# A change to a kernel

A Trainium2 kernel in raw Bass. Each change is traced through the code before it is run; then its result is given, and at the end why.

## The inputs

From the reference program:

~~~python
kernel_name = 'mk_metaformer_d2_conv_nchw128_0a6681'
~~~

The reference program's inputs, by name, type and shape:

~~~text
x: float32 [2, 128, 64, 64]
L0_conv_b1_offw: float32 [2, 128, 1, 1]
L0_conv_b1_offb: float32 [2]
L0_conv_b1_modw: float32 [1, 128, 1, 1]
L0_conv_b1_modb: float32 [1]
L0_conv_b1_regw: float32 [256, 128, 1, 1]
L0_conv_b1_gng: float32 [256]
L0_conv_b1_gnb: float32 [256]
L0_conv_b2_offw: float32 [2, 128, 1, 1]
L0_conv_b2_offb: float32 [2]
L0_conv_b2_modw: float32 [1, 128, 1, 1]
L0_conv_b2_modb: float32 [1]
L0_conv_b2_regw: float32 [256, 128, 1, 1]
L0_conv_b2_gng: float32 [256]
L0_conv_b2_gnb: float32 [256]
L0_conv_b3_offw: float32 [18, 128, 3, 3]
L0_conv_b3_offb: float32 [18]
L0_conv_b3_modw: float32 [9, 128, 3, 3]
L0_conv_b3_modb: float32 [9]
L0_conv_b3_regw: float32 [256, 128, 3, 3]
L0_conv_b3_gng: float32 [256]
L0_conv_b3_gnb: float32 [256]
L0_conv_b4_offw: float32 [98, 128, 7, 7]
L0_conv_b4_offb: float32 [98]
L0_conv_b4_modw: float32 [49, 128, 7, 7]
L0_conv_b4_modb: float32 [49]
L0_conv_b4_regw: float32 [256, 128, 7, 7]
L0_conv_b4_gng: float32 [256]
L0_conv_b4_gnb: float32 [256]
L0_conv_pool_w: float32 [256, 128, 1, 1]
L0_conv_pool_gng: float32 [256]
L0_conv_pool_gnb: float32 [256]
L0_conv_fuse_w: float32 [128, 1280, 1, 1]
L0_conv_fuse_gng: float32 [128]
L0_conv_fuse_gnb: float32 [128]
L0_ffn_router_w: float32 [128, 8]
L0_ffn_router_b: float32 [8]
L0_ffn_expert_w: float32 [8, 128, 128]
L0_ffn_expert_b: float32 [8, 128]
L1_conv_in_proj_w: float32 [512, 128]
L1_conv_dwconv_w: float32 [512, 1, 5, 5]
L1_conv_conv1d_w: float32 [256, 1, 4]
L1_conv_conv1d_b: float32 [256]
L1_conv_x_proj_w: float32 [40, 256]
L1_conv_dt_proj_w: float32 [256, 8]
L1_conv_dt_proj_b: float32 [256]
L1_conv_A_log: float32 [256, 16]
L1_conv_D: float32 [256]
L1_conv_out_proj_w: float32 [128, 256]
L1_conv_ca_fc1_w: float32 [16, 256]
L1_conv_ca_fc2_w: float32 [256, 16]
L1_conv_sa_conv_w: float32 [1, 2, 7]
L1_ffn_gate_w: float32 [64, 128]
L1_ffn_gate_b: float32 [64]
L1_ffn_weight1: float32 [64, 129, 512]
L1_ffn_weight2: float32 [64, 513, 128]
~~~

## The kernel

This version passes the check below. Parts that the changes do not touch are left out, as marked.

~~~python
from contextlib import ExitStack
import numpy as np
import concourse.bass as bass
from concourse import mybir
ALU = mybir.AluOpType
ACT = mybir.ActivationFunctionType
F32 = mybir.dt.float32
I32 = mybir.dt.int32
AX_X = mybir.AxisListType.X
P = 128
B = 2
H = W = 64
# ... lines 13 to 15 left out
TILES = N // TILE
TPG = 4
GROUPS = TILES // TPG
# ... lines 19 to 24 left out
TAPS = sum(TAPS_OF)
# ... lines 26 to 34 left out
    def __init__(self, eng, sem, base=0):
        self.eng, self.sem, self.base, self.n = eng, sem, base, 0
# ... lines 37 to 49 left out
    def sb(name, shape, dt=F32):
        return ctx.enter_context(nc.sbuf_tensor(f"{tag}_{name}", shape, dt))
    def pb(name, shape, dt=F32):
        return ctx.enter_context(nc.psum_tensor(f"{tag}_{name}", shape, dt))
    def sem(name):
        held.append(nc.alloc_semaphore(f"{tag}_{name}"))
        return held[-1]
# ... lines 57 to 59 left out
        _, _, sem = tools(nc, ctx, "id")
# ... lines 61 to 69 left out
def layer_norm(nc, tag, ident, x_dram, tok_sb, eps, chan_at=None):
    with ExitStack() as ctx:
        sb, pb, sem = tools(nc, ctx, tag)
# ... lines 73 to 83 left out
        turned = sem("turned")
# ... lines 85 to 96 left out
        def _(sp):
            for s in range(2):
                sp.dma_start(x_in[s][:], x_dram[0, :, s * SPAN:(s + 1) * SPAN]).then_inc(loaded[s], 16)
            for b in range(B):
                with sp.Fori(0, GPB // 2 - (1 if b == 0 else 0)) as i:
                    for s in range(2):
                        gl = 2 * i + s + (2 if b == 0 else 0)
                        g = b * GPB + gl
                        sp.wait_ge(turned, g - 1)
                        sp.dma_start(x_in[s][:], x_dram[b, :, bass.ds(gl * SPAN, SPAN)]).then_inc(loaded[s], 16)
        @block.tensor
        def _(pe):
            pe.sem_inc(back, 2)
            def turn(g, s):
# ... lines 111 to 114 left out
                last.then_inc(turned, 1)
# ... lines 116 to 133 left out
        def _(dve):
            nc.vector.memset(eps_sb[:], eps).then_inc(eps_set, 1)
            dve.sem_inc(tok_free, 2)
            with dve.Fori(0, GROUPS // 2) as i:
                for s in range(2):
                    g = 2 * i + s
                    own = Tally(dve, steps, g * PER)
                    dve.wait_ge(turned, g + 1)
# ... lines 142 to 164 left out
        def _(pool):
# ... lines 166 to 168 left out
            with pool.Fori(0, GROUPS // 2) as i:
                for s in range(2):
                    g = 2 * i + s
                    pool.wait_ge(normed, g + 1)
                    nc.gpsimd.tensor_copy(tok_sb[:, bass.ds(g * TPG, TPG), :], nrm[s][:]).then_inc(kept, 1)
            pool.wait_ge(kept, 2 + GROUPS)
        @block.scalar
        def _(act):
# ... lines 177 to 181 left out
            def put_back(b, gl, s):
# ... lines 183 to 186 left out
                src = chan_ps[s][:]
                if len(dest.shape) == 3:
                    src = src.rearrange("p (r c) -> p r c", c=dest.shape[2])
                nc.scalar.activation(dest, src, ACT.Copy).then_inc(chan_free, 1)
# ... lines 191 to 203 left out
def table_writer(sp, table, tok, written):
    quads = table.rearrange("(b y x) (v h c) -> b y x v h c", b=B, y=QSIDE, v=2, h=2)
    count = [0]
    def put(dst, src):
        sp.dma_start(dst, src).then_inc(written, 16)
# ... lines 209 to 219 left out
    def image(b):
        for r in range(2):
            src = tok[r * W:(r + 1) * W, b * (TILES // B):(b + 1) * (TILES // B), :]
            for v in range(2):
                for h in range(2):
                    dst = quads[b, 1 + r - v:r - v + H:2, 1 - h:1 - h + W, v, h]
                    put(dst.rearrange("t x c -> x t c"), src)
# ... lines 227 to 231 left out
def image_norm(nc, ident, d, table, t):
    x_dram, eps = d["x"], 1e-6
    with ExitStack() as ctx:
        sb, pb, sem = tools(nc, ctx, "ln0")
# ... lines 236 to 248 left out
        turned = sem("turned")
# ... lines 250 to 277 left out
        def _(pe):
            pe.sem_inc(back, 2)
            def turn(g, s):
# ... lines 281 to 284 left out
                last.then_inc(turned, 1)
# ... lines 286 to 301 left out
        def _(dve):
            nc.vector.memset(eps_sb[:], eps).then_inc(eps_set, 1)
            dve.sem_inc(tok_free, 2)
            with dve.Fori(0, GROUPS // 2) as i:
                for s in range(2):
                    g = 2 * i + s
                    own = Tally(dve, steps, g * PER)
                    dve.wait_ge(turned, g + 1)
# ... lines 310 to 330 left out
        def _(pool):
# ... lines 332 to 334 left out
            with pool.Fori(0, GROUPS // 2) as i:
                for s in range(2):
                    g = 2 * i + s
                    pool.wait_ge(normed, g + 1)
                    nc.gpsimd.tensor_copy(t.tok[:, bass.ds(g * TPG, TPG), :], nrm[s][:]).then_inc(kept, 1)
            pool.wait_ge(kept, 2 + GROUPS)
        @block.scalar
        def _(act):
            def load(b, gl, s):
                at = slice(gl * SPAN, (gl + 1) * SPAN) if isinstance(gl, int) else bass.ds(gl * SPAN, SPAN)
# ... lines 345 to 352 left out
            def put_back(b, gl, s, ahead):
# ... lines 354 to 356 left out
                dest = t.xpad[:, b, bass.ds(gl * (SPAN // W) + HALO, SPAN // W), HALO:HALO + W]
                nc.scalar.activation(dest, chan_ps[s][:].rearrange("p (r c) -> p r c", c=W),
                                     ACT.Copy).then_inc(chan_free, 1)
# ... lines 360 to 373 left out
SLOTS = 4
def deformable(nc, ident, table, t, xp_dram, tap_w, y_dram, stats_sb, mean_sb):
    assert TAPS % SLOTS == 0
    UPS = TAPS // SLOTS
    LOOPS = {2: 6, 2 + 6 * SLOTS: 5}
    SORT_AT = (53, 6 * SLOTS + 1)
    STAGE_AT = (6 * SLOTS + 1, 54)
    COUNT_LATE_AT = {1: 1, 6 * SLOTS + 1: 2, 11 * SLOTS + 1: 3}
# ... lines 382 to 387 left out
    VT = TPG // 2
    AT = TPG - VT
    LAG = 2
    ROWS = SPAN // W
    with ExitStack() as ctx:
        sb, pb, sem = tools(nc, ctx, "df")
        ow_sb, bias_sb, base_sb, row_sb = t.ow, t.bias, t.base, t.row
        corners = [t.corners[:, s] for s in range(SLOTS)]
        rows = [sb(f"rows{s}", [P, TPG], I32) for s in range(SLOTS)]
        sampled = [sb(f"sampled{s}", [P, TPG, P]) for s in range(2)]
        tapw = [sb(f"tapw{s}", [P, O]) for s in range(2)]
# ... lines 399 to 404 stand in the diff
        total = sb("total", [P, B])
        patch = sb("patch", [P, KMAX, HALF_ROWS * W])
        raw = sb("raw", [P, TPG, 3, TAPS])
        pos = sb("pos", [P, TPG, 2, TAPS])
        flo = sb("flo", [P, TPG, 2, TAPS])
        flo_i = sb("flo_i", [P, TPG, 2, TAPS], I32)
# ... lines 411 to 432 left out
        index_ready = sem("index_ready")
        weight_ready = sem("weight_ready")
        steps = sem("steps")
        tap_loaded = [sem(f"tap_loaded{s}") for s in range(2)]
        listed = sem("listed")
# ... lines 438 to 443 stand in the diff
        summed = sem("summed")
        turned = sem("turned")
        operand = sem("operand")
        multiplied = sem("multiplied")
        acc_free = sem("acc_free")
# ... lines 449 to 454 left out
        def group_loop(eng, unit, after=lambda g, ring, tap: None):
            for g in range(GROUPS):
                ring = g % 2
                tap = 0
                while tap < TAPS:
                    rounds = LOOPS.get(tap, 0)
                    if rounds:
                        with eng.Fori(0, rounds) as i:
                            for j in range(SLOTS):
                                u = tap + j
                                unit(g, ring, i + (g * UPS + u // SLOTS), i * SLOTS + u, u % SLOTS, u % 2)
                    else:
                        unit(g, ring, g * UPS + tap // SLOTS, tap, tap % SLOTS, tap % 2)
                    tap += max(1, rounds * SLOTS)
                    after(g, ring, tap - 1)
        @block.sync
        def _(sp):
            _, image = table_writer(sp, table, t.tok, t.written)
            def load_strip(b, gl):
                row = slice(gl * ROWS, gl * ROWS + STRIP_ROWS) if isinstance(gl, int) else bass.ds(gl * ROWS, STRIP_ROWS)
                sp.dma_start(strip[:], xp_dram[:, b, row, :]).then_inc(strip_loaded, 16)
            def load_tap(g, tap, pair):
                sp.wait_ge(multiplied, g * TAPS + tap + 3)
                at = slice(tap, tap + 1) if isinstance(tap, int) else bass.ds(tap, 1)
                sp.dma_start(tapw[pair][:].unsqueeze(1), tap_w[:, at, :]).then_inc(tap_loaded[pair], 16)
            def store(b, gl, br):
                at = slice(gl * SPAN, (gl + 1) * SPAN) if isinstance(gl, int) else bass.ds(gl * SPAN, SPAN)
# ... lines 482 to 487 left out
            def serve(b, gl, nb, ngl):
# ... lines 489 to 493 left out
                for rounds in (LOOPS[tap], LOOPS[tap + SLOTS * LOOPS[tap]]):
                    with sp.Fori(0, rounds) as i:
                        for j in range(SLOTS):
                            load_tap(g, i * SLOTS + (tap + j), (tap + j) % 2)
                    tap += rounds * SLOTS
# ... lines 499 to 526 left out
        def _(pool):
            def unit(g, ring, use, tap, slot, pair):
                n = g * TAPS + tap
                pool.wait_ge(summed, n + 1)
                pool.wait_ge(listed, n + 1)
                pool.sem_inc(fetch, 1)
                for j in range(TPG):
                    nc.gpsimd.indirect_dma_start(
                        corners[slot][:, j].rearrange("p v c -> p (v c)"), None, table,
                        bass.IndirectOffsetOnAxis(ap=rows[slot][:, j:j + 1], axis=0)).then_inc(gathered[slot], 16)
# ... lines 537 to 539 left out
        def _(dve):
            def place_weights(g, ring):
                if g > 0:
                    dve.wait_ge(weighed_v, 2 * g * TAPS)
                nc.vector.tensor_copy(weight_ps[:, 0:TAPS * VT * 4].rearrange("p (k w) -> p k w", w=VT * 4),
                                      weight_sb[:, bass.ds(ring, 1), :, 0:VT, :]
                                      .rearrange("p o k j c -> p (o k) (j c)")).then_inc(weight_placed, 1)
            def unit(g, ring, use, tap, slot, pair):
                n = g * TAPS + tap
                if isinstance(tap, int) and tap == 0:
                    place_weights(g, ring)
# ... lines 551 to 557 stand in the diff
                nc.vector.tensor_tensor(part_ps[:, 0:VT], corners[slot][:, 0:VT, 2:4, :], w[:, :, 2:4, :],
                                        ALU.mult).then_inc(weighed_v, 1)
                dve.wait_ge(weighed_v, 2 * (n + 1))
                dve.wait_ge(weighed_a, 4 * AT * (n + 1))
                left = corners[slot][:, :, 0, :]
                nc.vector.tensor_tensor(left, left, part_ps[:, :, 0, :], ALU.add).then_inc(paired, 1)
                nc.vector.tensor_tensor(part_ps[:, :, 1, :], corners[slot][:, :, 1, :], part_ps[:, :, 1, :],
                                        ALU.add).then_inc(paired, 1)
# ... lines 566 to 571 stand in the diff
                for h in range(HALVES):
                    nc.vector.bn_stats(stats_sb[:, br, h, bass.ds((g + 1) * 6, 6)],
                                       y_sb[br][:, h, :]).then_inc(y_counted, 1)
            def positions(c):
                own = Tally(dve, steps, c * PER)
                v = nc.vector
                def wide(ap):
                    return ap.unsqueeze(1).broadcast_to([P, TPG, TAPS])
                rows_of = row_sb[:, bass.ds(c * TPG, TPG)].unsqueeze(2).broadcast_to([P, TPG, TAPS])
# ... lines 581 to 593 left out
            def indices(c, ring):
                own = Tally(dve, steps, c * PER + PER_POSITION)
                v = nc.vector
                first_of = first_sb[:, bass.ds(c, 1)].unsqueeze(2).broadcast_to([P, TPG, TAPS])
# ... lines 598 to 607 left out
                v.tensor_tensor(index_sb[:, bass.ds(ring, 1)].rearrange("p o k j -> p (o j) k"),
                                rowi[:], first_of, ALU.add).then_inc(index_ready, 1)
# ... lines 610 to 623 left out
            def weights(c, ring):
                own = Tally(dve, steps, c * PER + PER_POSITION + PER_INDEX + PER_FACTOR)
                v = nc.vector
                for k, (m, f) in enumerate(((m_lo, pos), (m_lo, frac), (m_hi, pos), (m_hi, frac))):
                    dst = weight_sb[:, bass.ds(ring, 1), :, :, k].rearrange("p o k j -> p (o j) k")
                    own.done(v.tensor_tensor(dst, m[:], f[:, :, 1, :], ALU.mult))
                own.settle()
                assert own.n == 4, own.n
                dve.sem_inc(weight_ready, 1)
            def after(g, ring, tap):
# ... lines 634 to 641 left out
                if tap == INDEX_AT:
                    indices(g + 1, 1 - ring)
                if tap == FACTOR_AT:
                    factors(g + 1)
                if tap == WEIGHT_AT:
                    weights(g + 1, 1 - ring)
# ... lines 648 to 658 left out
                nc.vector.tensor_reduce(total[:, b:b + 1], t.xpad[:, b, HALO:HALO + H, HALO:HALO + W],
                                        mybir.AxisListType.XY, ALU.add).then_inc(reduced, 1)
            dve.wait_ge(reduced, B)
            nc.vector.tensor_scalar(mean_sb[:], total[:], 1.0 / L, None, ALU.mult).then_inc(averaged, 1)
            dve.wait_ge(loaded, 16 * OFFSET_LOADS)
            positions(0)
# ... lines 665 to 670 stand in the diff
            for late in range(1, len(BRANCHES)):
                count(GROUPS - 1, late)
            dve.wait_ge(y_counted, HALVES * ((GROUPS + 2) * len(BRANCHES) - 2) + 1)
        @block.tensor
        def _(pe):
            pe.sem_inc(turned, 2)
            pe.sem_inc(multiplied, 4)
            def convolve(c, half, part, parts):
                work = [None, *conv_taps]
                share = -(-len(work) // parts)
                for tap in work[part * share:(part + 1) * share]:
# ... lines 682 to 703 left out
            def turn(g, tap, pair):
                n = g * TAPS + tap
                pe.wait_ge(operand, n + 1)
                pe.wait_ge(summed, n + SLOTS + 1)
# ... lines 708 to 710 left out
                t.then_inc(turned, 1)
            def multiply(g, tap, pair, use, first=False, last=False, br=0):
                n = g * TAPS + tap
                pe.wait_ge(tap_loaded[pair], (use + 1) * 16)
# ... lines 715 to 728 left out
            for g in range(GROUPS):
                for tap in range(TAPS):
# ... lines 731 to 739 left out
                        known(g, tap - LAG)
                    elif g > 0:
                        known(g - 1, TAPS + tap - LAG)
            for tap in range(TAPS - LAG, TAPS):
                known(GROUPS - 1, tap)
# ... lines 745 to 754 stand in the diff
                row = half * (STRIP_ROWS - HALF_ROWS)
                for kx in shifts:
                    nc.scalar.activation(patch[:, kx].rearrange("p (r c) -> p r c", c=W),
                                         strip[:, row:row + HALF_ROWS, kx:kx + W], ACT.Copy).then_inc(patched, 1)
                if half == 1 and shifts[-1] == KMAX - 1:
                    act.wait_ge(patched, 2 * KMAX * (c + 1))
                    act.sem_inc(strip_free, 1)
            def sort(c, half):
# ... lines 763 to 766 left out
                for j in (2 * half, 2 * half + 1):
                    src, dst = conv_ps[:, j % 2], raw[:, j]
                    nc.scalar.activation(dst[:, :, 0:k4], src[:, 0:c3].rearrange("p (a k) -> p a k", a=3),
                                         ACT.Copy).then_inc(sorted_out, 1)
                    nc.scalar.activation(dst[:, :, k4:k4 + k3], src[:, c3:c1].rearrange("p (a k) -> p a k", a=3),
                                         ACT.Copy).then_inc(sorted_out, 1)
                    nc.scalar.activation(dst[:, :, TAPS - 2:TAPS], src[:, c1:c1 + 6].rearrange("p (k a) -> p a k", k=2),
                                         ACT.Copy).then_inc(sorted_out, 1)
                if half == 1:
# ... lines 776 to 799 stand in the diff
                act.wait_ge(turned, n + 3)
                nc.scalar.activation(turned_sb[pair][:], turn_ps[pair][:], ACT.Copy).then_inc(operand, 1)
            def copy_out(g, br):
                done = g * len(BRANCHES) + br
                act.wait_ge(multiplied, g * TAPS + LAST_TAP[br] + 5)
                act.wait_ge(y_free, done + 1 + len(BRANCHES))
                act.wait_ge(y_counted, counted_before(g, br))
                nc.scalar.activation(y_sb[br][:], acc_ps[:], ACT.Copy).then_inc(acc_free, 1)
            def counted_before(g, br):
                return HALVES * ((g + 1) * len(BRANCHES) + br - 1) + 1
            def finish(g, step):
                copy_out(g, len(BRANCHES) - 3 + step)
                operands(g, TAPS - LAG + step, step)
# ... lines 813 to 819 stand in the diff
                if isinstance(tap, int) and tap - LAG - 1 in LAST_TAP:
                    copy_out(g, LAST_TAP.index(tap - LAG - 1))
                operands(g, tap - LAG, pair)
            def after(g, ring, tap):
                for half, c in ((1, g + 1), (0, g + 2)):
                    if c < GROUPS and tap == SORT_AT[half]:
# ... lines 826 to 831 left out
                if tap == STAGE_AT[0]:
                    stage(g + 2, 0)
                shift = 2 * (tap - STAGE_AT[1])
                if 0 <= shift < KMAX:
                    stage(g + 2, 1, range(shift, min(shift + 2, KMAX)))
            stage(0, 0)
# ... lines 838 to 846 stand in the diff
                finish(GROUPS - 1, step)
EPS_GN = 1e-5
SLOTS_IN = len(BRANCHES) + 1
COLS_GN = B * SLOTS_IN * HALVES
def group_moments(nc, tag, average, mean, var, gamma, beta, scale, shift, cols, eps):
    with ExitStack() as ctx:
        sb, pb, sem = tools(nc, ctx, tag)
# ... lines 854 to 877 left out
        def _(dve):
# ... lines 879 to 893 left out
            own.done(nc.vector.tensor_tensor(scale[:], rstd[:], gamma[:], ALU.mult))
            own.settle()
            own.done(nc.vector.tensor_tensor(apart[:], gmean[:], scale[:], ALU.mult))
# ... lines 897 to 900 left out
def mix_tokens(nc, d, ident, fused, scale_f, shift_f, x_dram, out_dram, norm_sb):
    E = EXPERTS
    RING = 6
    with ExitStack() as ctx:
        sb, pb, sem = tools(nc, ctx, "mx")
# ... lines 906 to 933 left out
        share = sb("share", [P, TPG, 2])
# ... lines 935 to 984 left out
        def _(sp):
# ... lines 986 to 993 left out
            for dst, src in ((expert_w, d["expert_w"]), (router_w, d["router_w"]), (number, d["expert_number"])):
                sp.dma_start(dst[:], src).then_inc(loaded, 16)
# ... lines 996 to 1015 left out
        def _(pe):
# ... lines 1017 to 1044 left out
            def turn_back1(g):
# ... lines 1046 to 1048 left out
                elif g >= 1:
# ... lines 1050 to 1117 left out
        def _(act):
            act.wait_ge(cleared, 3)
            def activate(g):
                f = fused[:, cols(g)]
                nc.scalar.activation(f, f, ACT.Relu, bias=shift_f[:, g // GPB:g // GPB + 1],
                                     scale=scale_f[:, g // GPB:g // GPB + 1]).then_inc(active, 1)
            def keep_xn(g):
# ... lines 1125 to 1127 left out
                nc.scalar.activation(xn[g % 2][:], chan_ps[:], ACT.Copy).then_inc(xn_kept, 1)
            def keep_gate(g):
# ... lines 1130 to 1132 left out
                nc.scalar.activation(gate_t[:], small_ps[0:TPG * E, P:2 * P], ACT.Copy).then_inc(gate_kept, 1)
            def keep_norm(g):
                act.wait_ge(back2, g + 1)
                nc.scalar.activation(norm_sb[:, cols(g)], chan_ps[:], ACT.Copy).then_inc(norm_kept, 1)
# ... lines 1137 to 1164 left out
        def _(dve):
# ... lines 1166 to 1171 left out
            def every(ap):
                return ap.unsqueeze(2).broadcast_to([P, TPG, E])
            def weigh(g, j):
                t = g * TPG + j
                dve.wait_ge(gated, g + 1)
                dve.wait_ge(experted, t + 1)
                if t >= 2:
                    dve.wait_ge(accumulated, t - 1)
                v.tensor_tensor(product[j % 2][:], expert_ps[j % 2][:],
                                gate[g % 2][:, j, :].unsqueeze(2).broadcast_to([P, E, P]),
                                ALU.mult).then_inc(weighed, 1)
# ... lines 1183 to 1222 left out
            def shift(g):
                dve.wait_ge(routed, g + 1)
                own.done(v.tensor_tensor(logit[:], small_ps[:, 0:TPG * E].rearrange("p (j e) -> p j e", e=E),
                                         router_b[:].unsqueeze(1).broadcast_to([P, TPG, E]), ALU.add))
# ... lines 1227 to 1250 left out
            def choose_two(g):
                mine = gate[g % 2]
                own.done(v.tensor_tensor(share[:], top[:, :, 0:2],
                                         peak[:].unsqueeze(2).broadcast_to([P, TPG, 2]), ALU.mult))
                numbers = number[:].unsqueeze(1).broadcast_to([P, TPG, E])
# ... lines 1256 to 1261 left out
                own.done(v.tensor_tensor(mine[:], mine[:], every(share[:, :, 0]), ALU.mult))
                own.done(v.tensor_tensor(pick[:], pick[:], every(share[:, :, 1]), ALU.mult))
# ... lines 1264 to 1268 left out
            for i in rounds():
                if real(i):
                    weigh(i, 0)
                if real(i - 1):
                    spread2(i - 1)
                if real(i):
                    weigh(i, 1)
# ... lines 1276 to 1279 left out
                if real(i):
                    weigh(i, 2)
                if real(i + 1):
                    rank(i + 1)
                if real(i):
                    weigh(i, 3)
# ... lines 1286 to 1293 left out
def fuse(nc, d, ident, y_dram, stats_sb, mean_sb, x_dram, out_dram, norm_sb):
    with ExitStack() as ctx:
        sb, pb, sem = tools(nc, ctx, "fu")
# ... lines 1297 to 1306 left out
        scale = sb("scale", [P, COLS_GN])
# ... lines 1308 to 1317 left out
        def column(b, slot, h):
            return (b * SLOTS_IN + slot) * HALVES + h
        with ExitStack() as c2:
# ... lines 1321 to 1328 left out
            def _(sp):
                for dst, src in ((average, "average16"), (average_f, "average8"), (pool_w, "pool_w"),
                                 (fuse_w, "fuse_w"), (gamma, "gn_gamma"), (beta, "gn_beta"),
                                 (gamma_f, "fuse_gamma"), (beta_f, "fuse_beta")):
                    sp.dma_start(dst[:], d[src]).then_inc(loaded, 16)
# ... lines 1334 to 1358 left out
        group_moments(nc, "gm", average, mean, var, gamma, beta, scale, shift, COLS_GN, EPS_GN)
        TERMS = len(BRANCHES) * HALVES
        with ExitStack() as c2:
# ... lines 1362 to 1375 left out
            def _(sp):
                sp.sem_inc(multiplied, 2)
                for b in range(B):
                    with sp.Fori(0, GPB // 2) as i:
                        for s in range(2):
# ... lines 1381 to 1383 left out
                            for t in range(TERMS):
                                br, h = t // HALVES, t % HALVES
                                sp.dma_start(y_in[s][t][:], y_dram[br][b, h, :, bass.ds(gl * SPAN, SPAN)])\
                                    .then_inc(loaded[s], 16)
            @block.scalar
            def _(act):
                for b in range(B):
                    for h in range(HALVES):
                        c, n = column(b, SLOTS_IN - 1, h), b * HALVES + h
                        nc.scalar.activation(pooled[:, n:n + 1], mean[:, c:c + 1], ACT.Relu, bias=shift[:, c:c + 1],
                                             scale=scale[:, c:c + 1]).then_inc(pool_ready, 1)
                act.wait_ge(part, 1)
                nc.scalar.activation(pooled_part[:], part_ps[:, 0:B], ACT.Copy).then_inc(part_kept, 1)
                act.wait_ge(part_kept, 1)
                act.sem_inc(fused_done, 2)
                for b in range(B):
                    with act.Fori(0, GPB // 2) as i:
                        for s in range(2):
# ... lines 1402 to 1404 left out
                            for t in range(TERMS):
                                c = column(b, t // HALVES, t % HALVES)
                                nc.scalar.activation(y_in[s][t][:], y_in[s][t][:], ACT.Relu,
                                                     bias=shift[:, c:c + 1], scale=scale[:, c:c + 1])\
                                    .then_inc(active, 1)
                            act.wait_ge(multiplied, g + 3)
                            nc.scalar.activation(fused[:, bass.ds(g * SPAN, SPAN)], fuse_ps[s][:], ACT.Identity,
# ... lines 1412 to 1429 left out
            def _(dve):
                with dve.Fori(0, GROUPS) as g:
                    dve.wait_ge(fused_done, g + 3)
                    nc.vector.bn_stats(stats_f[:, bass.ds(g, 1), :].rearrange("p g k -> p (g k)"),
                                       fused[:, bass.ds(g * SPAN, SPAN)]).then_inc(counted, 1)
# ... lines 1435 to 1444 left out
class SampleTiles:
    def __init__(self, nc, ctx):
        sb, _, sem = tools(nc, ctx, "st")
        self.xpad = sb("xpad", [P, B, PADDED, PADDED])[:]
        self.corners = sb("corners", [P, SLOTS, TPG, 4, P])
# ... lines 1450 to 1473 left out
SPATIAL = 7
PE_TAPS = 8
POOL_TAPS = 7
def project_and_filter(nc, d, ident, norm_sb, u_dram, total_sb, peak_sb, ztotal_sb, zpeak_sb):
# ... lines 1478 to 1489 left out
    with ExitStack() as ctx:
        sb, pb, sem = tools(nc, ctx, "dw")
# ... lines 1492 to 1513 left out
        turned = sem("turned")
# ... lines 1515 to 1556 left out
        def _(pe):
# ... lines 1558 to 1576 left out
            def turn(m):
# ... lines 1578 to 1586 left out
                ins.then_inc(turned, 1)
# ... lines 1588 to 1598 left out
        def _(act):
            act.wait_ge(loaded, 32)
            act.wait_ge(cleared, 2)
            def diagonal(blk):
                if blk >= 2:
                    act.wait_ge(conv_done, (blk - 1) * GROUPS)
                for k, (ky, kx) in enumerate(pe_taps):
                    t = ky * DWK + kx
                    nc.scalar.activation(diag[blk % 2][:, k, :], ident[:], ACT.Copy,
                                         scale=dw_w[:, blk, t:t + 1]).then_inc(diagonals, 1)
            def place(m):
# ... lines 1610 to 1613 left out
                nc.scalar.activation(padded[m // GPB % 2][:, DWH + c * ROWS:DWH + (c + 1) * ROWS, DWH:DWH + W],
                                     image(proj_ps[m % 2]), ACT.Copy).then_inc(placed, 1)
            def scale(m):
                act.wait_ge(placed, needs_rows(m))
                for k, tap in enumerate(pool_taps):
# ... lines 1619 to 1621 left out
                    nc.scalar.activation(image(scaled[i % RING]), rows_at(m, *tap), ACT.Copy,
                                         scale=weight(m, tap)).then_inc(scaled_done, 1)
            def add_up(m):
# ... lines 1625 to 1627 left out
                if not is_z(m):
                    act.wait_ge(filtered, m + 1)
                    nc.scalar.activation(junk[m % 2][:], u[m % 4][:], ACT.Copy,
                                         accum_out=total_sb[:, blk, b, c:c + 1]).then_inc(totalled, 1)
                    return
                act.wait_ge(turned, m + 1 - CHUNKS // 2)
                for j in range(TPG):
                    at = b * (TILES // B) + c * TPG + j
                    ins = nc.scalar.activation(junk[m % 2][:, j * P:(j + 1) * P], turn_ps[m % 2][:, j, :], ACT.Copy,
# ... lines 1637 to 1641 left out
            for m in range(CHUNKS):
# ... lines 1643 to 1646 left out
                scale(m)
# ... lines 1648 to 1699 left out
def attention(nc, d, ident, total_sb, peak_sb, ztotal_sb, zpeak_sb, conv1_sb, zs_dram, gate_dram):
    RED = DI // 16
    with ExitStack() as ctx:
        sb, pb, sem = tools(nc, ctx, "at")
# ... lines 1704 to 1709 left out
        both = sb("both", [RED, B])
# ... lines 1711 to 1713 left out
        rows = sb("rows", [TILES, 2, P])
# ... lines 1715 to 1736 left out
        def _(sp):
            for dst, src in ((fc1, d["fc1"]), (fc2, d["fc2"]), (conv1_w, d["conv1_w"]),
                             (spatial_w, d["spatial_w"].partition_broadcast(TILES))):
                sp.dma_start(dst[:], src).then_inc(loaded, 16)
# ... lines 1741 to 1745 left out
            for k in range(2):
                for b in range(B):
                    t0 = b * (TILES // B)
                    sp.dma_start(zs_dram[k, b, half:half + L].rearrange("(t p) -> t p", p=P),
                                 rows[t0:t0 + TILES // B, k, :]).then_inc(written, 16)
            sp.wait_ge(written, 16 * (2 + 2 * B))
            for k in range(2):
                for b in range(B):
                    t0 = b * (TILES // B)
                    at = zs_dram[k, b]
                    src = bass.AP(tensor=at.tensor, offset=at.offset, ap=[[P, TILES // B], [1, P + SPATIAL - 1]])
                    sp.dma_start(window[t0:t0 + TILES // B, k, :], src).then_inc(windowed, 16)
# ... lines 1758 to 1777 left out
        def _(act):
            act.wait_ge(zturned, 2)
            for k in range(2):
                nc.scalar.activation(rows[:, k, :], ps[2 + k][0:TILES, 0:P], ACT.Copy).then_inc(rows_done, 1)
# ... lines 1782 to 1790 left out
        def _(dve):
# ... lines 1792 to 1812 left out
            for n in range(2 * SPATIAL):
                k, tap = n // SPATIAL, n % SPATIAL
                src = window[:, k, tap:tap + P]
                if n == 0:
                    v.tensor_scalar(acc[:], src, spatial_w[:, 0:1], None, ALU.mult).then_inc(summed, 1)
                else:
                    dve.wait_ge(summed, n)
                    v.scalar_tensor_tensor(out=acc[:], in0=src, scalar=spatial_w[:, n:n + 1], in1=acc[:],
                                           op0=ALU.mult, op1=ALU.add).then_inc(summed, 1)
            own.settle()
def causal(nc, tag, d, b, u_dram, conv1_sb, xs_sb):
    with ExitStack() as ctx:
        sb, _, sem = tools(nc, ctx, tag)
# ... lines 1826 to 1833 left out
        LP = L // PARTS
# ... lines 1835 to 1841 left out
        def _(dve):
# ... lines 1843 to 1846 left out
            for h in range(HALVES):
                dve.wait_ge(loaded[h], 32 if h == 0 else 16)
                for k in range(CONV1):
                    for q in range(PARTS):
                        src = u[h][:, q * LP + k:q * LP + k + LP]
                        dst = xs_sb[:, h, q * LP:(q + 1) * LP]
                        w = conv1_sb[:, h, b, k:k + 1]
                        if k == 0:
                            ins = nc.vector.tensor_scalar(dst, src, w, None, ALU.mult)
                        else:
                            dve.wait_ge(steps, n - PARTS + 1)
                            ins = nc.vector.scalar_tensor_tensor(out=dst, in0=src, scalar=w, in1=dst,
# ... lines 1859 to 1869 left out
def step_sizes(nc, tag, d, b, ident, xs_sb, delta_sb, dut_sb, bt_sb, c_dram):
# ... lines 1871 to 1873 left out
    with ExitStack() as ctx:
        sb, pb, sem = tools(nc, ctx, tag)
# ... lines 1876 to 1902 left out
        turned = sem("turned")
# ... lines 1904 to 1919 left out
        def _(pe):
# ... lines 1921 to 1935 left out
            def turn(c):
# ... lines 1937 to 1940 left out
                for q in range(2):
# ... lines 1942 to 1948 left out
                    t.then_inc(turned, 1)
# ... lines 1950 to 1959 left out
        def _(act):
            act.wait_ge(loaded, 16 * 3)
            act.wait_ge(one_set, 1)
            def keep_low(c):
                act.wait_ge(lowered, c + 1)
                if c >= 2:
                    act.wait_ge(spread, HALVES * (c - 1))
                    act.wait_ge(turned, 2 * (c - 1))
                    act.wait_ge(stored[c % 2], 16 * (c // 2))
                nc.scalar.activation(low[c % 2][:], low_ps[0:BC + DT_RANK, :], ACT.Copy).then_inc(kept, 1)
            def soften(c):
# ... lines 1971 to 1979 left out
                for h in range(HALVES):
                    act.wait_ge(valued, 4 * c + 2 * h + 2)
                    nc.scalar.activation(e_sb[s][h][:], e_sb[s][h][:], ACT.Exp, scale=-1.0).then_inc(exped, 1)
# ... lines 1983 to 1985 left out
            def keep_turned(c):
                for q in range(2):
                    act.wait_ge(turned, 2 * c + q + 1)
                    at = c * TPG + 2 * q
                    nc.scalar.activation(dut_sb[:, at:at + 2, :], dut_ps[q][:], ACT.Copy).then_inc(turn_kept, 1)
# ... lines 1991 to 2000 left out
            nc.scalar.activation(bt_sb[:], bt_ps[:], ACT.Copy).then_inc(turn_kept, 1)
            act.wait_ge(turn_kept, 2 * GPB + 1)
        @block.vector
        def _(dve):
# ... lines 2005 to 2008 left out
            for c in range(GPB):
# ... lines 2010 to 2029 left out
                if c >= 2:
                    dve.wait_ge(turned, 2 * (c - 1))
# ... lines 2032 to 2039 left out
def scan(nc, tag, d, b, ident, delta_sb, dut_sb, bt_sb, c_dram):
# ... lines 2041 to 2043 left out
    with ExitStack() as ctx:
        sb, pb, sem = tools(nc, ctx, tag)
# ... lines 2046 to 2060 left out
        turned = sem("turned")
# ... lines 2062 to 2078 left out
        def _(sp):
            sp.dma_start(a_log[:], d["a_log"]).then_inc(loaded, 16)
            def fetch(ch, n, s):
                k = ch * STATES + n
                sp.wait_ge(read_done, k * HALVES + 2)
                row = c_dram[b, bass.ds(n, 1), ch * CHUNK:(ch + 1) * CHUNK]
# ... lines 2085 to 2088 left out
        def _(act):
# ... lines 2090 to 2092 left out
            def prepare(ch, n, s):
                k = ch * STATES + n
                act.wait_ge(turned, k * HALVES + 2)
                for j in range(TPC):
                    t = ch * TPC + j
                    nc.scalar.activation(product[s][:, j, :], dut_sb[:, t, :], ACT.Copy,
                                         scale=bt_sb[:, t, bass.ds(n, 1)]).then_inc(multiplied, 1)
                for h in range(HALVES):
                    u = k * HALVES + h
                    act.wait_ge(scanned, u + 1)
                    nc.scalar.activation(decay[2 * s + h][:], delta_sb[:, h, ch * CHUNK:(ch + 1) * CHUNK], ACT.Exp,
                                         scale=a_sb[:, h, bass.ds(n, 1)]).then_inc(decayed, 1)
# ... lines 2105 to 2107 left out
        def _(pool):
            pool.sem_inc(read_done, RING)
            def weigh(ch, n, s):
                k = ch * STATES + n
                pool.wait_ge(c_loaded[s], k * 8 + (16 - 8 * s))
                for h in range(HALVES):
                    u = k * HALVES + h
                    pool.wait_ge(scanned, u + 1 + RING)
                    pool.wait_ge(added, u + 1)
                    nc.gpsimd.tensor_tensor(read[2 * s + h][:], state[2 * s + h][:], c_row[s][:],
                                            ALU.mult).then_inc(read_done, 1)
            for ch in range(CHUNKS):
                states(pool, ch, weigh)
        @block.vector
        def _(dve):
# ... lines 2123 to 2127 left out
            def keep_carry(u, n, h, r):
                dve.wait_ge(scanned, u + 1 + RING)
                dve.sem_inc(settled, 1)
                v.tensor_copy(carry[:, bass.ds(n, 1), h], state[r][:, CHUNK - 1:CHUNK]).then_inc(carried, 1)
# ... lines 2132 to 2134 left out
            def advance(ch, n, s):
                k = ch * STATES + n
                for h in range(HALVES):
                    u = k * HALVES + h
                    dve.wait_ge(decayed, u + 1)
                    dve.wait_ge(turned, u + 1 + RING)
                    dve.wait_ge(read_done, u + 1)
                    dve.wait_ge(carried, u + 1)
                    v.tensor_tensor_scan(out=state[2 * s + h][:], data0=decay[2 * s + h][:], data1=drive_ps[h][:],
                                         initial=carry[:, bass.ds(n, 1), h], op0=ALU.mult,
# ... lines 2145 to 2147 left out
                    elif not isinstance(n, int) or n > 0:
                        keep_carry(u - 1, n - 1, 1, 2 * (1 - s) + 1)
                    elif ch > 0:
                        keep_carry(u - 1, STATES - 1, 1, 3)
                    if isinstance(n, int) and n == 0 and ch > 0:
# ... lines 2153 to 2159 left out
        def _(pe):
            pe.sem_inc(turned, RING)
            pe.sem_inc(added, RING)
            def turn(k, s, h):
# ... lines 2164 to 2170 left out
                t.then_inc(turned, 1)
            def gather(ch, n, s, h):
                u = (ch * STATES + n) * HALVES + h
                first = isinstance(n, int) and n == 0
                last = isinstance(n, int) and n == STATES - 1
# ... lines 2176 to 2184 left out
            def step(ch, n, s):
                k = ch * STATES + n
                ends = isinstance(n, int) and n == STATES - 1 and ch == CHUNKS - 1
                if not ends:
                    turn(k + 1, 1 - s, 0)
                if not isinstance(n, int) or n > 0:
                    gather(ch, n - 1, 1 - s, 1)
                elif ch > 0:
# ... lines 2193 to 2201 left out
def gate_and_project(nc, tag, d, b, ident, xs_sb, yt_sb, u_dram, gate_dram, x_dram, out_dram):
    with ExitStack() as ctx:
        sb, pb, sem = tools(nc, ctx, tag)
# ... lines 2205 to 2217 left out
        turned = sem("turned")
# ... lines 2219 to 2252 left out
        def _(dve):
            v = nc.vector
            def weigh(c):
                s = c % 2
                dve.wait_ge(loaded[s], (c // 2 + 1) * 16 * (1 + HALVES))
                v.tensor_tensor(z[s][:], z[s][:], att[s][:].unsqueeze(1).broadcast_to([P, HALVES, SPAN]),
                                ALU.mult).then_inc(weighed, 1)
            def mix(c):
                s = c % 2
                dve.wait_ge(turned, c + 1)
# ... lines 2263 to 2290 left out
        def _(pe):
            pe.wait_ge(w_loaded, 32)
            def turn(c):
# ... lines 2294 to 2299 left out
                t.then_inc(turned, 1)
# ... lines 2301 to 2324 left out
        sb, _, _ = tools(nc, ctx, "l1")
# ... lines 2326 to 2355 left out
SPECIALISTS = 64
# ... lines 2357 to 2361 left out
def expert_weights(sp, d, w1, w2, loaded, g, s):
    sp.dma_start(w1[s][:], d["w1"][:, bass.ds(g * EPG, EPG), :]).then_inc(loaded[s], 16)
    sp.dma_start(w2[s][:], d["w2"][:, bass.ds(g * EPG, EPG)]).then_inc(loaded[s], 16)
def choose(nc, d, ident, norm_sb, tok_sb, chosen, pooled_sb, w1, w2, w_loaded):
    with ExitStack() as ctx:
        sb, pb, sem = tools(nc, ctx, "ch")
# ... lines 2368 to 2386 left out
        turned = sem("turned")
# ... lines 2388 to 2396 left out
        def _(sp):
            sp.wait_ge(cleared, 1)
            for b in range(B):
                rows = slice(b * SPECIALISTS, (b + 1) * SPECIALISTS)
                sp.dma_start(gate_w[:, b, rows], d["gate_w"]).then_inc(loaded, 16)
                sp.dma_start(gate_b[rows, :], d["gate_b"]).then_inc(loaded, 16)
# ... lines 2403 to 2405 left out
        def _(pe):
# ... lines 2407 to 2417 left out
            for t in range(TPI + 1):
                if t < TPI:
                    if t >= 2:
                        pe.wait_ge(turn_kept, t - 1)
                    nc.tensor.transpose(turn_ps[t % 2][:, 0:P], chosen[:, t * TILE:(t + 1) * TILE],
                                        ident[:]).then_inc(turned, 1)
# ... lines 2424 to 2432 left out
        def _(act):
# ... lines 2434 to 2443 left out
            for t in range(TPI):
                act.wait_ge(turned, t + 1)
                if t >= 2:
                    act.wait_ge(pooled, t - 1)
                nc.scalar.activation(chosen_tok[t % 2][:], turn_ps[t % 2][:, 0:P], ACT.Copy).then_inc(turn_kept, 1)
            act.wait_ge(pooled, TPI)
            for b in range(B):
                nc.scalar.activation(pooled_sb[:, b, :], pool_ps[b][:, 0:SPECIALISTS],
                                     ACT.Copy).then_inc(pooled_kept, 1)
# ... lines 2453 to 2473 left out
def specialists(nc, d, ident, pooled_sb, back_sb, w1, w2, w_loaded):
    ROWS = B * EPG
    with ExitStack() as ctx:
        sb, pb, sem = tools(nc, ctx, "sx")
# ... lines 2478 to 2491 left out
        turned = sem("turned")
# ... lines 2493 to 2521 left out
        def _(pe):
            def first(g, s, use):
                pe.wait_ge(w_loaded[s], (use + 1) * 32)
# ... lines 2525 to 2529 left out
            def turn(g, s):
# ... lines 2531 to 2535 left out
                m.then_inc(turned, 1)
# ... lines 2537 to 2554 left out
        def _(dve):
# ... lines 2556 to 2566 left out
            def bias_first(g, s):
                dve.wait_ge(first_done, g + 1)
                if g >= 2:
                    dve.wait_ge(turned, g - 1)
# ... lines 2571 to 2583 left out
        def _(act):
            act.sem_inc(active, 2)
            for g in range(EGROUPS):
                s = g % 2
                act.wait_ge(turned, g + 1)
# ... lines 2589 to 2594 left out
        sb, pb, sem = tools(nc, ctx, "gb")
# ... lines 2596 to 2643 left out
        sb, _, sem = tools(nc, ctx, "l1f")
# ... lines 2645 to 2663 left out
        sb, _, _ = tools(nc, ctx, "main")
# ... lines 2665 to 2675 left out
def shape_constants():
# ... lines 2677 to 2680 left out
        for tap in range(k * k):
# ... lines 2682 to 2684 left out
    rows = np.tile((2.0 * (np.arange(TILES) % (TILES // B))).astype(np.float32), (P, 1))
# ... lines 2686 to 2755 left out
~~~

## The check

Each version is built for the chip and then run in the instruction-level simulator with its race detector on. The run must end, and the outputs must be finite and agree with the reference within bounds. A version can fail by a data race, a semaphore race, a deadlock, NaN or inf, wrong values, a read of memory that it has not written, or a refusal by the build. The simulator fills memory that was never written with NaN and refuses most reads of bytes that still belong to an earlier tile.

## Change 1, to the kernel above

~~~diff
--- before.py
+++ after.py
@@ -399,6 +399,7 @@
         turned_sb = [sb(f"turned{s}", [P, SPAN]) for s in range(2)]
         index_sb = sb("index", [P, 2, TAPS, TPG], I32)
         weight_sb = sb("weight", [P, 2, TAPS, TPG, 4])
+        share = [sb(f"share{s}", [P, AT, 4]) for s in range(SLOTS)]
         ones = sb("ones", [1, P])
         first_sb = sb("first", [P, GROUPS + 1])
         strip = sb("strip", [P, STRIP_ROWS, PADDED])
@@ -438,6 +439,7 @@
         fetch = sem("fetch")
         gathered = [sem(f"gathered{s}") for s in range(SLOTS)]
         weight_placed = sem("weight_placed")
+        dealt = sem("dealt")
         weighed_v = sem("weighed_v")
         weighed_a = sem("weighed_a")
         paired = sem("paired")
@@ -551,7 +553,15 @@
                     dve.wait_ge(weight_placed, g + 1)
                 w = weight_ps[:, bass.ds(tap * (VT * 4), VT * 4)].rearrange("p (j v) -> p j v", v=4)\
                     .unsqueeze(3).broadcast_to([P, VT, 4, P])
+                if not isinstance(tap, int) or tap + 2 < TAPS:
+                    deal(ring, tap + 2, (slot + 2) % SLOTS)
+                elif g + 1 < GROUPS:
+                    deal(1 - ring, tap + 2 - TAPS, (slot + 2) % SLOTS)
                 dve.wait_ge(gathered[slot], (use + 1) * (16 * TPG))
+                if not isinstance(tap, int) or tap + SLOTS < TAPS:
+                    list_rows(ring, tap + SLOTS, slot)
+                elif g + 1 < GROUPS:
+                    list_rows(1 - ring, tap + SLOTS - TAPS, slot)
                 near = corners[slot][:, 0:VT, 0:2, :]
                 nc.vector.tensor_tensor(near, near, w[:, :, 0:2, :], ALU.mult).then_inc(weighed_v, 1)
                 dve.wait_ge(summed, n + SLOTS)
@@ -566,6 +576,14 @@
                 dve.wait_ge(turned, n + 1)
                 dve.wait_ge(paired, 2 * (n + 1))
                 nc.vector.tensor_tensor(sampled[pair][:], left, part_ps[:, :, 1, :], ALU.add).then_inc(summed, 1)
+            def deal(ring, tap, slot):
+                nc.vector.tensor_copy(share[slot][:].unsqueeze(1),
+                                      weight_sb[:, bass.ds(ring, 1), bass.ds(tap, 1), VT:TPG, :]
+                                      .rearrange("p o k j c -> p (o k) j c")).then_inc(dealt, 1)
+            def list_rows(ring, tap, slot):
+                nc.vector.tensor_copy(rows[slot][:].unsqueeze(1),
+                                      index_sb[:, bass.ds(ring, 1), bass.ds(tap, 1), :]
+                                      .rearrange("p o k j -> p (o k) j")).then_inc(listed, 1)
             def count(g, br):
                 done = g * len(BRANCHES) + br
                 dve.wait_ge(acc_free, done + 4)
@@ -665,6 +683,11 @@
             indices(0, 0)
             factors(0)
             weights(0, 0)
+            dve.wait_ge(index_ready, 1)
+            for slot in range(SLOTS):
+                list_rows(0, slot, slot)
+            for tap in range(2):
+                deal(0, tap, tap)
             dve.sem_inc(y_counted, 1 + HALVES * (len(BRANCHES) - 1))
             dve.sem_inc(summed, SLOTS)
             group_loop(dve, unit, after)
@@ -745,10 +768,6 @@
         @block.scalar
         def _(act):
             act.wait_ge(cleared, CLEARS)
-            def list_rows(ring, tap, slot):
-                nc.scalar.activation(rows[slot][:].unsqueeze(1),
-                                     index_sb[:, bass.ds(ring, 1), bass.ds(tap, 1), :].rearrange("p o k j -> p (o k) j"),
-                                     ACT.Copy).then_inc(listed, 1)
             def stage(c, half, shifts=range(KMAX)):
                 if shifts[0] == 0:
                     act.wait_ge(strip_loaded, 16 * (c + 1))
@@ -776,28 +795,20 @@
                     act.wait_ge(sorted_out, SORTS * TPG * (c + 1))
                     m = raw[:, :, 2, :]
                     nc.scalar.activation(m, m, ACT.Sigmoid).then_inc(offset_ready, 1)
-            def weigh(g, ring, use, tap, slot):
-                if isinstance(tap, int) and tap == 0:
-                    act.wait_ge(weight_ready, g + 1)
+            def weigh(g, use, tap, slot):
+                act.wait_ge(dealt, g * TAPS + tap + 1)
                 act.wait_ge(gathered[slot], (use + 1) * (16 * TPG))
-                if not isinstance(tap, int) or tap + SLOTS < TAPS:
-                    list_rows(ring, tap + SLOTS, slot)
-                elif g + 1 < GROUPS:
-                    act.wait_ge(index_ready, g + 2)
-                    list_rows(1 - ring, tap + SLOTS - TAPS, slot)
                 for v in range(4):
                     if v == 2:
                         act.wait_ge(summed, g * TAPS + tap + SLOTS)
                     for j in range(VT, TPG):
                         src = corners[slot][:, j, v, :]
                         dst = src if v < 2 else part_ps[:, j, v - 2, :]
-                        w = weight_sb[:, bass.ds(ring, 1), bass.ds(tap, 1), j, v:v + 1]\
-                            .rearrange("p g k c -> p (g k c)")
-                        nc.scalar.activation(dst, src, ACT.Copy, scale=w).then_inc(weighed_a, 1)
+                        nc.scalar.activation(dst, src, ACT.Copy,
+                                             scale=share[slot][:, j - VT, v:v + 1]).then_inc(weighed_a, 1)
             def operands(g, tap, pair):
                 n = g * TAPS + tap
                 act.wait_ge(multiplied, n + 3)
-                act.wait_ge(turned, n + 3)
                 nc.scalar.activation(turned_sb[pair][:], turn_ps[pair][:], ACT.Copy).then_inc(operand, 1)
             def copy_out(g, br):
                 done = g * len(BRANCHES) + br
@@ -813,7 +824,7 @@
                 if step == LAG - 1:
                     copy_out(g, len(BRANCHES) - 1)
             def unit(g, ring, use, tap, slot, pair):
-                weigh(g, ring, use, tap, slot)
+                weigh(g, use, tap, slot)
                 if isinstance(tap, int) and tap < LAG:
                     finish(g - 1, tap)
                     return
@@ -838,9 +849,6 @@
             sort(0, 0)
             stage(0, 1)
             sort(0, 1)
-            act.wait_ge(index_ready, 1)
-            for slot in range(SLOTS):
-                list_rows(0, slot, slot)
             stage(1, 0)
             group_loop(act, unit, after)
             for step in range(LAG):
~~~

### Trace

1. The diff, hunk by hunk.
- Adds four SBUF tiles `share[s]`, [P, 2, 4] F32 each (AT = 4 - 2 = 2): 32 bytes per partition each, 128 in all.
- Adds semaphore `dealt`.
- DVE `unit`: adds `deal` for tap + 2 before the `gathered` wait and `list_rows` for tap + 4 after it.
- DVE: defines `deal` (weight_sb to share) and `list_rows` (index_sb to rows).
- DVE prologue: `index_ready` wait, four `list_rows`, two `deal`.
- ACT: removes its `list_rows`.
- ACT `weigh`: waits on `dealt`, loses the `weight_ready` and `index_ready` waits, takes its scale from `share`.
- ACT `operands`: removes `act.wait_ge(turned, n + 3)`.
- ACT: the call to `weigh` and the prologue listing change to match.

2. `dealt` counts. The prologue deals taps 0 and 1, so `dealt` reaches 2. DVE unit n then deals n + 2. ACT waits `dealt >= g * TAPS + tap + 1`: 1 for tap 0, 2 for tap 1, 3 for tap 2, which comes from DVE unit 0 before any wait on ACT's unit 0 work. For the last group, taps TAPS-2 and TAPS-1 deal nothing, and their own deals came two units earlier. The increments total GROUPS * TAPS, exactly the final wait. No deadlock follows from this count.

3. Is `share[slot]` overwritten while ACT reads it? DVE unit n writes share[(n+2) % 4], last read by ACT for n - 2. DVE unit n - 2 ended after `dve.wait_ge(weighed_a, 4 * AT * (n + 1))`, taken there with that unit's index, so all eight ACT instructions of n - 2 had completed. That closes the reuse. The scale operand `share[slot][:, j - VT, v:v + 1]` is [P, 1] F32, with j - VT in 0..1, legal for ACTIVATE.

4. Is `rows[slot]` rewritten during a gather? DVE writes it after `dve.wait_ge(gathered[slot], (use + 1) * (16 * TPG))`, that is 64 per use, so all four gathers from that slot have landed. Pool waits `listed >= n + 1` before reading. Four prologue lists plus one per unit give listed = 4 + n + 1 after unit n; Pool unit n + 4 needs n + 5. The counts agree. For integer operands on VectorE the Trainium skill's VectorE page gives exactness below 2^24, and the old ScalarE copy was fp32.

5. Do the new reads of index_sb and weight_sb follow their writes? In the prologue, `dve.wait_ge(index_ready, 1)` covers the index; `weights` runs `own.settle()` after its four products. For later groups the indices are written on DVE itself by `after` at INDEX_AT, and intervening units wait on later DVE completions (`weighed_v`, `paired`). ACT's old `index_ready` wait of g + 2 fell at tap TAPS - 4, and DVE cannot pass that tap without ACT, so INDEX_AT came earlier. The value of WEIGHT_AT is left out; the deal of the next group starts at tap TAPS - 2, and whether the weights are ready there cannot be formed from the printed lines.

6. The removed wait. `operands(g, tap)` reads `turn_ps[pair]`, which PE's `turn` writes with `t.then_inc(turned, 1)`. PE begins with `pe.sem_inc(turned, 2)`, so turned >= n + 3 meant n + 1 transposes done, the one for n included. What remains is `act.wait_ge(multiplied, n + 3)`, with `pe.sem_inc(multiplied, 4)` at the start. Does that imply the transpose?

7. Middle trip, n = 10. multiplied >= 13 means nine multiplies done, taps 0 to 8 (one per tap, as `LAST_TAP[br] + 5` in `copy_out` confirms). PE issues `known(g, tap - LAG)` within iteration tap; multiply 8 belongs to iteration 10. If the left-out lines place turn(10) before it, the TensorE page of the Trainium skill, which says matmuls complete in program order, orders turn(10) first. So the steady state may be covered, and the deletion looks like removal of a redundant wait.

8. First trips. For n = 0 the wait is multiplied >= 3, already met by the initial 4. For n = 1 it is multiplied >= 4, again met by the initial 4. No PE transpose stands behind either. ACT executes operands(0, 0) in its unit with tap 2, and operands(0, 1) with tap 3.

9. Does another wait of ACT order turn(0) before operands(0, 0)? In unit 2, `weigh` waits `summed >= 2 + 4 = 6`; `summed` starts at 4, so DVE's sums of taps 0 and 1 are done. Sum 1 waited `dve.wait_ge(turned, n + 1)` = 2, met by the initial 2. Only sum 2 waits turned >= 3. The gather of tap 2 needs Pool's `summed >= 3`, and `dealt >= 3` comes from DVE unit 0. None passes through turn(0). `copy_out` could add a multiplied wait, but it runs only where tap - 3 is in LAST_TAP, and its threshold LAST_TAP + 5 is 5 or more; at tap 2 the index is -1, so it does not run before operands(0, 0).

10. Does the reverse order hold? turn(0) waits `operand >= 1` and `summed >= 5`. The two passes of `finish(-1, step)` in units 0 and 1 provide operand 1 and 2, so turn(0) need not follow operands(0, 0), the third increment. Thus PE writes turn_ps[0] and ACT reads turn_ps[0] with neither order imposed. The same holds for n = 1: unit 3 needs sum 2, which waits turned >= 3, only turn(0).

11. Consequence. turn(0) may run after sum 0, while ACT waits for sum 1; timing would often favour the transpose, yet nothing makes it complete first, and convolution work shares PE's queue. The PSUM page of the Trainium skill adds that a TensorE write and a ScalarE read in the same bank and quadrant at once raise a collision. A late transpose would also yield stale operands, a later symptom.

12. Weighing. The dealing and listing move closes on its counts. The missing `turned` wait leaves the first two PSUM reads unordered with the transposes on every schedule, and a race detector should report that before any value comparison. The forecast is a data race on `turn_ps`.

Verdict before the run: it fails with a data race (chance of passing: 6 in 100).

### Result

The version failed with a data race.

~~~text
PsumBankConflict: PSUM bank conflict (core 0): Activation READ(df_turn_ps0) and the earlier PE WRITE(df_turn_ps0) both use PSUM bank 0, partitions 0-31, and nothing orders them: the earlier instruction is PE instruction #432 and engine Activation is only synchronized with PE instructions through #428.
Prior Instruction I-20859 :  PE Matmult out=[dt.float32@df_turn_ps0_set+384:[[512, 128], [1, 128]]] in=[dt.float32@main_ident_set:[[128, 128], [1, 128]], dt.float32@df_sampled0_set+384:[[512, 128], [1, 128]]] start_tensor_calc=True stop_tensor_calc=True is_transpose=True tile_size=(128, 128) tile_position=(0, 0)  update:S[df_turned]++1
Current Instruction I-33807 : ACT Activation wait:S[df_multiplied]>=R[Activation_tmp_33787] out=[dt.float32@df_turned0_set:[[512, 128], [1, 512]]] in=[dt.float32@df_turn_ps0_set:[[512, 128], [1, 512]], 0, 1, 0] func=ActivationFunctionType.Copy  update:S[df_operand]++1
~~~

## Trying a fix

Step 6 named the deleted wait, and steps 8 to 10 its first trips. In the message, ACT's copy I-33807 waits only on `df_multiplied` and reads `df_turn_ps0`; the transpose I-20859 is PE instruction #432, while Activation is synchronized with PE only through #428. The repair restores `turned >= n + 3`.

~~~diff
--- before.py
+++ after.py
@@ -810,4 +810,5 @@
                 n = g * TAPS + tap
                 act.wait_ge(multiplied, n + 3)
+                act.wait_ge(turned, n + 3)
                 nc.scalar.activation(turned_sb[pair][:], turn_ps[pair][:], ACT.Copy).then_inc(operand, 1)
             def copy_out(g, br):
~~~

With `pe.sem_inc(turned, 2)`, the restored wait means n + 1 transposes are complete, so the read of `turn_ps[pair]` follows its own transpose. It stood in the passing kernel and adds no count. The remaining risk is in the moved code: ACT no longer waits on `weight_ready` or `index_ready`, and whether WEIGHT_AT's products are settled before the deal at tap TAPS - 2 rests on left-out lines. The counts of `dealt` and `listed` close, so a pass is likely. Chance of passing: 83 in 100.

The patched version passed the check.

The pass confirms that the restored wait cures the fault and that the moved listing and dealing hold together in the simulator, the next group's weights included; the patched version was not run on a chip. The patch gives up only the deletion of that wait, and the rest of the change stays. At later taps the wait may add nothing, which rests on left-out lines. No other printed place needs mending.

## Why change 1 failed

The deciding rule is the message's: two engines that use one PSUM bank and the same partitions need an order between them. The Trainium skill's PSUM page says the same. The deleted line supplied that order in the original kernel, since n + 3 less the initial 2 gives n + 1 finished calls of `turn`. A chip could be harmed: the page reports wrong data and an error on overlap, and an early read would take old contents.

The trace in hindsight. Steps 8 to 10 decided it: the initial 4 meets `multiplied` >= 3 and >= 4, and the DVE route ends one call of `turn` short. Step 9 is wrong on one point: `copy_out` does run before operands(0, 0), because `finish(-1, step)` calls it in units 0 and 1. Its `multiplied` threshold there is LAST_TAP[br] - TAPS + 5, at most 4, which the initial 4 meets, so it puts none of PE's transposes before the read and the conclusion of the step stands. Step 7 rested on left-out lines for the place of `turn` in PE's loop, and the runs do not settle whether later taps were covered. Step 5 left open the readiness of the next group's weights, and its index order leaned on the unseen INDEX_AT. The patched version keeps the dealing and the listing where the change put them and passes, which settles both for the simulator.

To carry over. When a wait is deleted as redundant with another semaphore, subtract both initial increments and trace the first trips, because a wait met by its starting credit orders none of the work that comes after that credit. The deletion is safe where another chain of waits gives the order on those trips too.
